# A change to a kernel

A Trainium2 kernel in Tile for eight cores. Each change is traced through the code before it is run; then its result is given, and at the end why.

## The inputs

From the reference program:

~~~python
kernel_name = 'mk_adj_ffn_d1_adj_r2_c0cf47'
_drawn_inputs = setup_float32
def setup_float32(seed: int=0):
    np.random.seed(seed)
    _w = jnp.asarray
    def _rec_inputs():
        import jax
        import jax.numpy as jnp
        _gk = jax.random.key(0)
        x = 7.22e-05 + 1 * jax.random.normal(jax.random.fold_in(_gk, 1), (64, 128, 512), jnp.float32)
        _a = jax.random.bernoulli(jax.random.fold_in(_gk, 2), 0.125, (64, 128, 128))
        _a = jnp.logical_or(_a, jnp.swapaxes(_a, -1, -2))
        _a = jnp.logical_or(_a, jnp.eye(128, dtype=bool))
        _af = _a.astype(jnp.float32)
        _af = _af * jax.random.uniform(jax.random.fold_in(_gk, 3), (64, 128, 128), jnp.float32, 0.05, 4.42607)
        adj = _af
        return (x, adj)
    x, adj = _rec_inputs()
    def _L0_gnn_setup():
        import jax, jax.numpy as jnp
        import numpy as np
        NUM_HEADS = 16
        key = jax.random.key(0)
        ks = jax.random.split(key, 7)
        B, N, D = (16, 256, 512)
        return {'x': jax.random.normal(ks[0], (B, N, D), dtype=jnp.float32), 'spatial_encoding': jax.random.normal(ks[1], (B, N, N), dtype=jnp.float32), 'edge_encoding': jax.random.normal(ks[2], (B, N, N), dtype=jnp.float32), 'Wq': jax.random.normal(ks[3], (D, D), dtype=jnp.float32) * D ** (-0.5), 'Wk': jax.random.normal(ks[4], (D, D), dtype=jnp.float32) * D ** (-0.5), 'Wv': jax.random.normal(ks[5], (D, D), dtype=jnp.float32) * D ** (-0.5), 'Wo': jax.random.normal(ks[6], (D, D), dtype=jnp.float32) * D ** (-0.5)}
    _L0_gnn_all = _L0_gnn_setup()
    _L0_gnn_in = {k: v for k, v in _L0_gnn_all.items() if k in ('Wq', 'Wk', 'Wv', 'Wo')}
    del _L0_gnn_all
    def _L0_ffn_setup():
        import jax, jax.numpy as jnp
        import numpy as np
        B, S, D, E, K = (4, 1024, 512, 8, 2)
        EPS, W_THRES, TEMP = (0.0001, 0.1, 1.0)
        key = jax.random.key(0)
        k1, k2, k3, k4, k5 = jax.random.split(key, 5)
        x = jax.random.normal(k1, (B, S, D), dtype=jnp.float32)
        gate_W = jax.random.normal(k2, (D, E), dtype=jnp.float32) * 0.02
        gate_b = jnp.zeros((E,), dtype=jnp.float32)
        expert_W = jax.random.normal(k3, (E, D, D), dtype=jnp.float32) * 0.02
        expert_b = jnp.zeros((E, D), dtype=jnp.float32)
        return {'x': x, 'gate_W': gate_W, 'gate_b': gate_b, 'expert_W': expert_W, 'expert_b': expert_b}
    _L0_ffn_all = _L0_ffn_setup()
    _L0_ffn_in = {k: v for k, v in _L0_ffn_all.items() if k in ('gate_W', 'gate_b', 'expert_W', 'expert_b')}
    del _L0_ffn_all
    return {'x': x, 'adj': adj, 'L0_gnn_Wq': _L0_gnn_in['Wq'], 'L0_gnn_Wk': _L0_gnn_in['Wk'], 'L0_gnn_Wv': _L0_gnn_in['Wv'], 'L0_gnn_Wo': _L0_gnn_in['Wo'], 'L0_ffn_gate_W': _L0_ffn_in['gate_W'], 'L0_ffn_gate_b': _L0_ffn_in['gate_b'], 'L0_ffn_expert_W': _L0_ffn_in['expert_W'], 'L0_ffn_expert_b': _L0_ffn_in['expert_b']}
def setup_float32(seed=0):
    import zlib
    import numpy as np
    out = dict(_drawn_inputs(seed))
    spreads = {'L0_ffn_gate_b': (0.0, 0.1), 'L0_ffn_expert_b': (0.0, 0.1)}
    factors = {}
    for name, (base, spread) in spreads.items():
        noise = np.random.default_rng([zlib.crc32(name.encode()), seed]).standard_normal(out[name].shape)
        drawn = base * np.exp(spread * noise) if base else spread * noise
        out[name] = jnp.asarray(drawn.astype(out[name].dtype))
    for name, factor in factors.items():
        out[name] = (out[name] * factor).astype(out[name].dtype)
    return out
def setup_inputs():
    return {k: jnp.asarray(v).astype(jnp.bfloat16) for k, v in setup_float32(0).items()}
~~~

## The kernel

This version passes the check below.

~~~python
import numpy as np
import ml_dtypes
from concourse import mybir
import concourse.bass as bass
from concourse.libnrt import (
    PhysicalAddress,
    get_dma_mask_from_physical,
    logical_to_physical_core_id,
)
BF = mybir.dt.bfloat16
F32 = mybir.dt.float32
U32 = mybir.dt.uint32
ALU = mybir.AluOpType
ACT = mybir.ActivationFunctionType
AX = mybir.AxisListType
ENG = mybir.EngineType
NB = 8
EPS = 1e-4
WTH = 0.1
def input_shard_spec():
    m = ("core_a", "core_b", "hbm")
    return {"x": (m, None, None), "adj": (m, None, None)}
def kernel(tc, ins, outs):
    nc = tc.nc
    out = outs[0]
    x, adj = ins["x"], ins["adj"]
    pid_sp = nc.sync.partition_id()
    is0 = pid_sp == 0
    bf = ml_dtypes.bfloat16
    ident_np = np.eye(128, dtype=np.float32).astype(bf)
    sel_np = np.zeros((128, 4, 128), np.float32)
    for i in range(4):
        for g in range(4):
            sel_np[32 * i + g, g, :] = 1.0
    blk_np = np.zeros((128, 32), np.float32)
    for p in range(128):
        blk_np[p, p % 32] = 2.0
    const_np = np.concatenate(
        [ident_np, blk_np.astype(bf), sel_np.reshape(128, 512).astype(bf)], axis=1
    )
    const_d = nc.inline_tensor(const_np)
    with (
        tc.tile_pool(name="cst", bufs=1) as cst,
        tc.tile_pool(name="sb", bufs=2) as sb,
        tc.tile_pool(name="small", bufs=2) as sm,
        tc.tile_pool(name="psS", bufs=1, space=bass.MemoryType.PSUM) as psS,
        tc.tile_pool(name="psM", bufs=1, space=bass.MemoryType.PSUM) as psM,
        tc.tile_pool(name="psF", bufs=1, space=bass.MemoryType.PSUM) as psF,
        tc.tile_pool(name="psT", bufs=1, space=bass.MemoryType.PSUM) as psT,
        tc.tile_pool(name="psO", bufs=1, space=bass.MemoryType.PSUM) as psO,
    ):
        const = cst.tile([128, 672], BF, name="const")
        xs = [cst.tile([128, 2, 512], BF, name=f"xs{p}") for p in range(4)]
        adjs = cst.tile([128, NB, 128], BF, name="adjs")
        adjR = [cst.tile([128, 4, 4, 128], BF, name=f"adjR{h}") for h in range(2)]
        adjT = [None] * NB
        wraw = [cst.tile([128, 4, 512], BF, name=f"wraw{i}") for i in range(3)]
        wraw.append(wraw[0])
        wT = [cst.tile([128, 4, 512], BF, name=f"wT{i}") for i in range(4)]
        ew = [cst.tile([128, 4, 512], BF, name=f"ew{e}") for e in range(8)]
        eb = cst.tile([8, 512], BF, name="eb")
        gw = cst.tile([128, 4, 8], BF, name="gw")
        gb = cst.tile([1, 8], BF, name="gb")
        ones1 = cst.tile([1, 128], BF, name="ones1")
        recv = cst.tile([128, NB, 7, 512], BF, name="recv")
        xnT = [cst.tile([128, 4, 256], BF, name=f"xnT{p}") for p in range(2)] * 2
        QT = [cst.tile([128, 4, 256], BF, name=f"QT{p}") for p in range(3)]
        KT = [cst.tile([128, 4, 256], BF, name=f"KT{p}") for p in range(3)]
        QT.append(QT[0])
        KT.append(KT[0])
        V = [cst.tile([128, 16, 33], BF, name=f"V{b}") for b in range(NB)]
        negm = [cst.tile([128, 4, 32], BF, name=f"negm{i}") for i in range(2)]
        iota8 = cst.tile([128, 8], F32, name="iota8")
        nhalf = cst.tile([128, 2], F32, name="nhalf")
        tph = psT.tile([128, 2, 512], BF, name="tph")
        ob = psO.tile([128, 512], F32, name="ob")
        tn = [0]
        def tp_tile():
            tn[0] += 1
            return tph[:, tn[0] % 2, :]
        ident = const[:, 0:128]
        blk = const[:, 128:160].unsqueeze(1).to_broadcast([128, 4, 32])
        sel = const[:, 160:672].rearrange("p (g m) -> p g m", g=4)
        W = [ins["L0_gnn_Wq"], ins["L0_gnn_Wk"], ins["L0_gnn_Wv"], ins["L0_gnn_Wo"]]
        xr = x.rearrange("(p b) n d -> p n b d", b=2)
        def wload(eng, i):
            eng.dma_start(wraw[i][:], W[i].rearrange("(c p) d -> p c d", p=128))
        nc.sync.dma_start(xs[0][:], xr[0])
        nc.scalar.dma_start(const[:], const_d[:, :])
        wload(nc.sync, 0)
        wload(nc.scalar, 1)
        nc.sync.dma_start(xs[1][:], xr[1])
        nc.sync.dma_start(adjs[:], adj.rearrange("b n m -> n b m"))
        wload(nc.sync, 2)
        nc.sync.dma_start(xs[2][:], xr[2])
        nc.sync.dma_start(xs[3][:], xr[3])
        nc.sync.dma_start(gw[:], ins["L0_ffn_gate_W"].rearrange("(c p) e -> p c e", p=128))
        nc.sync.dma_start(gb[:], ins["L0_ffn_gate_b"].rearrange("(o e) -> o e", o=1))
        nc.sync.dma_start(eb[:], ins["L0_ffn_expert_b"][:, :])
        for e in range(8):
            nc.sync.dma_start(
                ew[e][:], ins["L0_ffn_expert_W"][e].rearrange("(c p) f -> p c f", p=128)
            )
        nc.gpsimd.memset(nhalf[:], -0.5)
        for t in negm:
            nc.vector.memset(t[:], 0.0)
        for b in range(NB):
            nc.gpsimd.memset(V[b][:, :, 32:33], 1.0)
        nc.gpsimd.memset(ones1[:], 1.0)
        nc.gpsimd.iota(iota8[:], pattern=[[1, 8]], base=0, channel_multiplier=0,
                       allow_small_or_imprecise_dtypes=True)
        with tc.collective(
            replica_groups=[list(range(8))], shared_outs=[recv[:]], sems=NB
        ) as cc:
            def ln_stats(srcs, tag):
                n = len(srcs)
                mv = sm.tile([128, n, 2], F32, name="mv", tag="mv" + tag)
                rs = sm.tile([128, n], F32, name="rs", tag="rs" + tag)
                for q, src in enumerate(srcs):
                    st = sm.tile([128, 6], F32, name="bnst", tag="bnst" + tag)
                    nc.vector.bn_stats(st[:], src)
                    nc.vector.bn_aggr(mv[:, q, :], st[:])
                nc.gpsimd.tensor_scalar(rs[:], mv[:, :, 1], 1e-5, None, op0=ALU.add)
                nc.gpsimd.tensor_tensor(rs[:], rs[:], nhalf[:, 0:n], op=ALU.pow)
                return mv, rs
            def ln_apply(dst, src, mv, rs, q):
                nc.vector.tensor_scalar(
                    dst, src, mv[:, q, 0:1], rs[:, q:q + 1],
                    op0=ALU.subtract, op1=ALU.mult,
                )
            def transpose4(dst, src, eng=None):
                ps = tp_tile().rearrange("p (k n) -> p k n", k=4)
                for k in range(4):
                    nc.tensor.transpose(ps[:, k, :], src[:, k * 128:(k + 1) * 128], ident)
                nc.scalar.copy(dst, ps)
            wn = [0]
            def wtrans(i):
                for hf in range(2):
                    ps = psS.tile([128, 2, 512], BF, name="wtp", tag=f"S{wn[0] % 4}")
                    for kk in range(2):
                        kd = 2 * hf + kk
                        for c in range(4):
                            nc.tensor.transpose(
                                ps[:, kk, c * 128:(c + 1) * 128],
                                wraw[i][:, c, kd * 128:(kd + 1) * 128], ident,
                            )
                    if wn[0] % 2:
                        nc.vector.tensor_copy(wT[i][:, 2 * hf:2 * hf + 2, :], ps[:])
                    else:
                        nc.scalar.copy(wT[i][:, 2 * hf:2 * hf + 2, :], ps[:])
                    wn[0] += 1
            def ln1(p):
                mv, rs = ln_stats([xs[p][:, q, :] for q in range(2)], "a")
                xns = []
                for q in range(2):
                    xn = sb.tile([128, 512], BF, name="xn", tag="xn")
                    ln_apply(xn[:], xs[p][:, q, :], mv, rs, q)
                    xns.append(xn)
                return [
                    (lambda q=q: transpose4(xnT[p][:, :, q * 128:(q + 1) * 128], xns[q]))
                    for q in range(2)
                ]
            def mm_tile(tag=None):
                if tag is None:
                    return psM.tile([128, 512], F32, name="mm", tag="mm")
                return psS.tile([128, 512], F32, name="mms", tag=tag)
            def proj_qk(p, i, oo, tag=None, dve=False):
                ps = mm_tile(tag)
                for q in range(2):
                    o = 2 * oo + q
                    for k in range(4):
                        nc.tensor.matmul(
                            ps[:, q * 256:(q + 1) * 256],
                            wT[i][:, k, o * 128:(o + 1) * 128],
                            xnT[p][:, k, :], start=(k == 0), stop=(k == 3),
                        )
                d = (QT, KT)[i][p][:, 2 * oo:2 * oo + 2, :]
                pr = ps[:].rearrange("p (q t) -> p q t", q=2)
                if dve:
                    nc.vector.tensor_scalar(
                        d, pr, 512.0 ** -0.5 if i == 0 else 1.0, None, op0=ALU.mult)
                else:
                    nc.scalar.activation(
                        d, pr, ACT.Copy, scale=512.0 ** -0.5 if i == 0 else 1.0)
            def proj_v(b, tag=None):
                ps = mm_tile(tag)
                p, q = divmod(b, 2)
                for k in range(4):
                    nc.tensor.matmul(
                        ps[:], xnT[p][:, k, q * 128:(q + 1) * 128], wT[2][:, k, :],
                        start=(k == 0), stop=(k == 3),
                    )
                nc.scalar.copy(V[b][:, :, 0:32], ps[:].rearrange("p (h d) -> p h d", h=16))
            def proj(p):
                r = []
                for i in range(2):
                    for oo in range(2):
                        r.append(lambda i=i, oo=oo: proj_qk(p, i, oo))
                for q in range(2):
                    r.append(lambda q=q: proj_v(2 * p + q))
                return r
            def adj_t(b, tag=None):
                ps = mm_tile(tag)
                for j in range(4):
                    for i in range(4):
                        nc.tensor.matmul(
                            ps[32 * i:32 * i + 32, j * 128:(j + 1) * 128],
                            adjs[:, b, 32 * j:32 * j + 32], ident,
                            start=True, stop=True, tile_position=(0, 32 * i),
                            skip_group_check=True,
                        )
                adjT[b] = sb.tile([128, 4, 128], BF, name="adjT", tag="adjT", bufs=3)
                nc.scalar.copy(adjT[b][:].rearrange("p j n -> p (j n)"), ps[:])
            def adj_r(hf, j, tag=None):
                ps = mm_tile(tag)
                for i in range(4):
                    nc.tensor.matmul(
                        ps[32 * i:32 * i + 32, :], ident[:, 32 * j:32 * j + 32],
                        adjs[:, 4 * hf:4 * hf + 4, :].rearrange("p b m -> p (b m)"),
                        start=True, stop=True, tile_position=(0, 32 * i),
                        skip_group_check=True,
                    )
                nc.scalar.copy(adjR[hf][:, j].rearrange("p b m -> p (b m)"), ps[:])
            def score_mm(T, b, bias, lh, rh, nmT=None):
                p, q = divmod(b, 2)
                ts = slice(q * 128, (q + 1) * 128)
                for j in range(4):
                    for i in range(4):
                        r = slice(32 * i, 32 * i + 32)
                        nc.tensor.matmul(
                            T[i][:, :, 32 * j:32 * j + 32], bias[r, j, :], blk[r],
                            start=(j == 0), stop=True, tile_position=(32 * i, 0),
                            skip_group_check=(j > 0),
                        )
                for g in range(4):
                    for i in range(4):
                        r = slice(32 * i, 32 * i + 32)
                        nc.tensor.matmul(
                            T[i][:, g, :], lh[p][r, g, ts], rh[p][r, g, ts],
                            start=False, stop=True, tile_position=(32 * i, 0),
                            skip_group_check=True,
                        )
                if nmT is not None:
                    for g in range(4):
                        for i in range(4):
                            r = slice(32 * i, 32 * i + 32)
                            nc.tensor.matmul(
                                T[i][:, g, :], sel[r, g, :], nmT[r, :],
                                start=False, stop=True, tile_position=(32 * i, 0),
                                skip_group_check=True,
                            )
            def score_tiles(name):
                return [psS.tile([128, 4, 128], F32, name=f"{name}{i}", tag=f"S{i}")
                        for i in range(4)]
            def scores(b):
                S = score_tiles("S")
                score_mm(S, b, adjT[b], QT, KT)
                for i in range(4):
                    nc.vector.tensor_reduce(
                        negm[b % 2][:, i, 0:4], S[i][:], axis=AX.X, op=ALU.max, negate=True
                    )
            def max_t(b):
                ps = tp_tile()[:, 0:128]
                nc.tensor.transpose(
                    ps, negm[b % 2][:].rearrange("p a c -> p (a c)"), ident)
                nmT = sb.tile([128, 128], BF, name="nmT", tag="nmT")
                nc.scalar.copy(nmT[:], ps)
                return nmT
            def scores_t(b, nmT):
                ST = score_tiles("ST")
                score_mm(ST, b, adjR[b // 4][:, :, b % 4, :], KT, QT, nmT)
                PT = []
                for i in range(4):
                    t = sb.tile([128, 4, 128], BF, name="PT", tag=f"PT{i}")
                    nc.scalar.activation(t[:], ST[i][:], ACT.Exp)
                    PT.append(t)
                return PT
            def pv(b, PT, hf, oN):
                nm = negm[b % 2]
                o = ob[:, 0:264].rearrange("p (i g d) -> p i g d", i=2, g=4)
                for ii in range(2):
                    for g in range(4):
                        h = 4 * g + 2 * hf + ii
                        nc.tensor.matmul(
                            o[:, ii, g, :], PT[2 * hf + ii][:, g, :], V[b][:, h, :],
                            start=True, stop=True,
                        )
                rr = sm.tile([128, 2, 4], F32, name="rr", tag="rr")
                mk = sm.tile([128, 2, 4], F32, name="mk", tag="mk")
                nc.vector.reciprocal(rr[:], o[:, :, :, 32])
                nc.vector.scalar_tensor_tensor(
                    mk[:], o[:, :, :, 32], 128.0, nm[:, 2 * hf:2 * hf + 2, 0:4],
                    op0=ALU.not_equal, op1=ALU.logical_or,
                )
                nc.vector.tensor_tensor(rr[:], rr[:], mk[:], op=ALU.mult)
                nc.vector.tensor_tensor(
                    oN[:, :, 2 * hf:2 * hf + 2, :].rearrange("p g i d -> p i g d"),
                    o[:, :, :, 0:32],
                    rr[:].unsqueeze(3).to_broadcast([128, 2, 4, 32]), op=ALU.mult,
                )
            def out_proj(b, oT):
                ps = mm_tile()
                for k in range(4):
                    nc.tensor.matmul(ps[:], oT[:, k, :], wT[3][:, k, :],
                                     start=(k == 0), stop=(k == 3))
                x2 = sb.tile([128, 512], BF, name="x2", tag="x2")
                nc.vector.tensor_tensor(x2[:], ps[:], xs[b // 2][:, b % 2, :], op=ALU.add)
                mv, rs = ln_stats([x2[:]], "b")
                x2n = sb.tile([128, 512], BF, name="x2n", tag="x2n")
                ln_apply(x2n[:], x2[:], mv, rs, 0)
                return x2, x2n
            def gate_mm(x2T):
                gp = ob[:, 264:272]
                nc.tensor.matmul(gp, ones1[:], gb[:], start=True, stop=False)
                for k in range(4):
                    nc.tensor.matmul(gp, x2T[:, k, :], gw[:, k, :],
                                     start=False, stop=(k == 3))
                return gp
            def gate(gp):
                s = sm.tile([128, 8], F32, name="s", tag="s")
                nc.vector.tensor_scalar(s[:], gp, EPS, None, op0=ALU.max)
                t8 = sm.tile([128, 8], F32, name="t8", tag="t8")
                i8 = sm.tile([128, 8], U32, name="i8", tag="i8")
                nc.vector.max(t8[:], s[:])
                d8 = sm.tile([128, 8], F32, name="d8", tag="d8")
                nc.vector.tensor_scalar(d8[:], t8[:], t8[:, 0:1], None, op0=ALU.subtract)
                e8 = sm.tile([128, 8], F32, name="e8", tag="e8")
                es = sm.tile([128, 1], F32, name="es", tag="es")
                nc.scalar.activation(e8[:], d8[:], ACT.Exp, accum_out=es[:])
                nc.vector.max_index(i8[:], t8[:], s[:])
                oh = sm.tile([128, 2, 8], F32, name="oh", tag="oh")
                nc.vector.tensor_tensor(
                    oh[:], iota8[:].unsqueeze(1).to_broadcast([128, 2, 8]),
                    i8[:, 0:2].unsqueeze(2).to_broadcast([128, 2, 8]), op=ALU.is_equal)
                ri = sm.tile([128, 1], F32, name="ri", tag="ri")
                nc.vector.reciprocal(ri[:], es[:])
                w2 = sm.tile([128, 2], F32, name="w2", tag="w2")
                wt = sm.tile([128, 1], F32, name="wt", tag="wt")
                nc.vector.tensor_scalar(w2[:], e8[:, 0:2], ri[:], WTH, op0=ALU.mult, op1=ALU.max)
                nc.vector.scalar_tensor_tensor(
                    wt[:], w2[:, 0:1], w2[:, 1:2], w2[:, 0:1], op0=ALU.add, op1=ALU.bypass)
                rt = sm.tile([128, 1], F32, name="rt", tag="rt")
                nc.vector.reciprocal(rt[:], wt[:])
                nc.vector.tensor_scalar(w2[:], w2[:], rt[:], 0.5, op0=ALU.mult, op1=ALU.mult)
                c1 = sm.tile([128, 8], F32, name="c1", tag="c1")
                cb = sm.tile([128, 8], BF, name="cb", tag="cb")
                nc.vector.tensor_scalar(c1[:], oh[:, 0, :], w2[:, 0:1], None, op0=ALU.mult)
                nc.vector.scalar_tensor_tensor(
                    cb[:], oh[:, 1, :], w2[:, 1:2], c1[:], op0=ALU.mult, op1=ALU.add)
                return cb
            def comb_scale(cb, x2T):
                ct = tp_tile()[0:8, 0:128]
                nc.tensor.transpose(ct, cb[:], ident)
                cT = sb.tile([8, 128], BF, name="cT", tag="cT")
                nc.scalar.copy(cT[:], ct)
                xe = []
                for hf in range(2):
                    ps = mm_tile()
                    for q in range(4):
                        e = 4 * hf + q
                        nc.tensor.matmul(
                            ps[:, q * 128:(q + 1) * 128],
                            cb[:, e:e + 1].to_broadcast([128, 128]), ident,
                            start=True, stop=True)
                    cB = sb.tile([128, 4, 128], BF, name="cB", tag="cB")
                    nc.scalar.copy(cB[:].rearrange("p e n -> p (e n)"), ps[:])
                    t = sb.tile([128, 4, 4, 128], BF, name="xe", tag=f"xe{hf}")
                    nc.vector.tensor_tensor(
                        t[:], x2T[:].unsqueeze(1).to_broadcast([128, 4, 4, 128]),
                        cB[:].unsqueeze(2).to_broadcast([128, 4, 4, 128]), op=ALU.mult)
                    xe.append(t)
                return cT, xe
            def ffn(b, x2, cT, xe):
                st = {}
                def piece(e):
                    if e == 0:
                        st["ps"] = psF.tile([128, 512], F32, name="ff", tag="ff")
                        nc.tensor.matmul(st["ps"][:], cT[:], eb[:], start=True, stop=False)
                    ps = st["ps"]
                    for k in range(4):
                        nc.tensor.matmul(
                            ps[:], xe[e // 4][:, e % 4, k, :], ew[e][:, k, :],
                            start=False, stop=(e == 7 and k == 3))
                    if e == 7:
                        ot = sb.tile([128, 512], BF, name="ot", tag="ot")
                        nc.vector.tensor_tensor(ot[:], ps[:], x2[:], op=ALU.add)
                        nc.sync.dma_start(out[b], ot[:])
                        send(b, ot)
                return [lambda e=e: piece(e) for e in range(8)]
            def rank0_store(b):
                nc.sync.dma_start(
                    out.rearrange("(r b) n d -> n b r d", r=8)[:, b, 1:8, :],
                    recv[:, b], cond=is0, cond_hint=True,
                )
            def send(b, ot):
                for arm in tc.SwitchCoreId([ENG.Pool], n=256):
                    r = arm.logical % 8
                    base = arm.logical - r
                    node = arm.node_id_4 & 1
                    dst = logical_to_physical_core_id(base, node, trn_type="TRN2")
                    if r == 0:
                        if b > 0:
                            if b == 1:
                                cc.wait_entry_barrier(synchronizes=[recv[:]])
                            tot = 0
                            for q in range(1, 8):
                                src = logical_to_physical_core_id(
                                    base + q, node, trn_type="TRN2")
                                tot += bin(get_dma_mask_from_physical(src, dst)).count("1")
                            cc.wait_inc(cc.sems[b - 1], tot, acquire=[recv[:, b - 1]])
                    elif b < NB:
                        me = arm.pa.phys
                        pa = PhysicalAddress.from_phys(dst)
                        cc.remote_dma(
                            recv[:, b, r - 1, :], ot[:], remote_sem=cc.sems[b],
                            pid=pa.pnc, routing_id=pa.rid,
                            dma_engine_mask=get_dma_mask_from_physical(me, dst),
                        )
                if b > 0:
                    rank0_store(b - 1)
            fill = []
            def filler(n):
                for _ in range(n):
                    if fill:
                        fill.pop(0)()
            tr = ln1(0)
            wtrans(0)
            for f in tr:
                f()
            tr1 = ln1(1)
            proj_qk(0, 0, 0, "S2")
            proj_qk(0, 0, 1, "S3", dve=True)
            wtrans(1)
            proj_qk(0, 1, 0, "S0")
            proj_qk(0, 1, 1, "S1", dve=True)
            adj_t(0, "S2")
            fill += [lambda j=j: adj_r(0, j) for j in range(4)]
            wload(nc.sync, 3)
            wtrans(2)
            proj_v(0, "S0")
            proj_v(1, "S1")
            fill += [lambda: adj_t(1)] + tr1 + proj(1)
            prev = None
            for b in range(NB):
                scores(b)
                x2T = None
                if prev is not None:
                    x2T = sb.tile([128, 4, 128], BF, name="x2T", tag="x2T")
                    transpose4(x2T[:], prev[2])
                filler(4 if b == 0 else 2)
                if prev is not None:
                    gp = gate_mm(x2T)
                nmT = max_t(b)
                if prev is not None:
                    cb = gate(gp)
                filler(2)
                PT = scores_t(b, nmT)
                filler(2)
                oN = sb.tile([128, 4, 4, 32], BF, name="oN", tag="oN")
                pv(b, PT, 0, oN)
                if prev is not None:
                    cT, xe = comb_scale(cb, x2T)
                pv(b, PT, 1, oN)
                filler(2)
                oT = sb.tile([128, 4, 128], BF, name="oT", tag="oT")
                transpose4(oT[:], oN[:].rearrange("p g i d -> p (g i d)"))
                if prev is not None:
                    fill += ffn(b - 1, prev[1], cT, xe)
                if b == 0:
                    wtrans(3)
                filler(1)
                x2, x2n = out_proj(b, oT)
                if b in (0, 2):
                    p = b // 2 + 2
                    tr = ln1(p)
                    fill[:0] = tr + proj(p)
                if b < NB - 2:
                    fill.insert(0, lambda bb=b + 2: adj_t(bb))
                filler(2)
                if b in (0, 1, 3):
                    filler(max(0, len(fill) - (6 if b else 0)))
                if b == 2:
                    fill += [lambda j=j: adj_r(1, j) for j in range(4)]
                prev = (b, x2, x2n)
            x2T = sb.tile([128, 4, 128], BF, name="x2T", tag="x2T")
            filler(4)
            transpose4(x2T[:], prev[2])
            gp = gate_mm(x2T)
            filler(2)
            cb = gate(gp)
            filler(len(fill))
            cT, xe = comb_scale(cb, x2T)
            fill += ffn(NB - 1, prev[1], cT, xe)
            filler(8)
            send(NB, None)
~~~

## The check

Each version is built for the chip and then run in the instruction-level simulator with its race detector on. The run must end, and the outputs must be finite and agree with the reference within bounds. A version can fail by a data race, a semaphore race, a deadlock, NaN or inf, wrong values, a read of memory that it has not written, or a refusal by the build. The simulator fills memory that was never written with NaN and refuses most reads of bytes that still belong to an earlier tile. Tile gives a tile its slot at its first write; tiles of one tag take their slots in the order in which the code first writes them, while other ready work may be reordered; a deadlock over slots is found when the kernel is built. The race detector takes semaphore waits and drains, with what follows from them, as order. Queue order serves between TensorE's matmuls and transposes, except in the row-tile case below; on another engine it does not order a compute instruction's write after an earlier compute instruction's read, whatever the distance. It also counts as data races, when nothing orders them, two engines on one PSUM bank and 32-partition quadrant, reads included; two matmuls from different row tiles of one tiling mode into one bank and quadrant; and two Pool instructions in which different Q7 cores both read or both write the same 16 partitions, the cores being counted from each operand's start partition. A wait on an engine's compute instruction covers its earlier compute instructions. Most reads of SBUF or PSUM bytes last written under another tensor's name are refused, padding included.

## Change 1, to the kernel above

~~~diff
--- before.py
+++ after.py
@@ -15,6 +15,10 @@
 AX = mybir.AxisListType
 ENG = mybir.EngineType
 NB = 8
+NS = 6
+NT = NS * 2 + 7
+CAP = NS
+I32 = mybir.dt.int32
 EPS = 1e-4
 WTH = 0.1
 def input_shard_spec():
@@ -39,6 +43,20 @@
         [ident_np, blk_np.astype(bf), sel_np.reshape(128, 512).astype(bf)], axis=1
     )
     const_d = nc.inline_tensor(const_np)
+    tri_np = np.concatenate(
+        [np.triu(np.ones((128, 128), np.float32), 1), np.ones((128, 128), np.float32)], axis=1
+    ).astype(bf)
+    tri_d = nc.inline_tensor(tri_np)
+    tl = np.arange(NT, dtype=np.float32)
+    row = np.concatenate([
+        np.tile(128.0 * np.arange(CAP), 8),
+        np.repeat(tl, 8),
+        128.0 * CAP * np.arange(8),
+        tl,
+    ]).astype(np.float32)
+    cf_np = np.tile(row, (128, 1))
+    cf_d = nc.inline_tensor(cf_np)
+    NCF = row.shape[0]
     with (
         tc.tile_pool(name="cst", bufs=1) as cst,
         tc.tile_pool(name="sb", bufs=2) as sb,
@@ -57,12 +75,22 @@
         wraw = [cst.tile([128, 4, 512], BF, name=f"wraw{i}") for i in range(3)]
         wraw.append(wraw[0])
         wT = [cst.tile([128, 4, 512], BF, name=f"wT{i}") for i in range(4)]
-        ew = [cst.tile([128, 4, 512], BF, name=f"ew{e}") for e in range(8)]
+        ew = cst.tile([128, 4, 8 * 512], BF, name="ew")
+        tri = cst.tile([128, 256], BF, name="tri")
+        cf = cst.tile([128, NCF], F32, name="cf")
+        zero = cst.tile([128, 512], BF, name="zero")
+        cum = [cst.tile([128, 8], BF, name=f"cum{i}") for i in range(NS)]
+        ohk = cst.tile([128, NS, 2, 8], F32, name="ohk")
+        posk = cst.tile([128, NS, 2], F32, name="posk")
+        wk = cst.tile([128, NS, 2], F32, name="wk")
+        xb = [cst.tile([128, 512], F32, name=f"xb{i}") for i in range(NS)]
         eb = cst.tile([8, 512], BF, name="eb")
         gw = cst.tile([128, 4, 8], BF, name="gw")
         gb = cst.tile([1, 8], BF, name="gb")
         ones1 = cst.tile([1, 128], BF, name="ones1")
-        recv = cst.tile([128, NB, 7, 512], BF, name="recv")
+        recv = nc.dram_tensor("recv", [NB, 7, 128, 512], BF)
+        xd = nc.dram_tensor("xd", [8 * CAP * 128, 512], BF)
+        yd = nc.dram_tensor("yd", [NT * 128, 512], BF)
         xnT = [cst.tile([128, 4, 256], BF, name=f"xnT{p}") for p in range(2)] * 2
         QT = [cst.tile([128, 4, 256], BF, name=f"QT{p}") for p in range(3)]
         KT = [cst.tile([128, 4, 256], BF, name=f"KT{p}") for p in range(3)]
@@ -94,14 +122,23 @@
         wload(nc.sync, 2)
         nc.sync.dma_start(xs[2][:], xr[2])
         nc.sync.dma_start(xs[3][:], xr[3])
+        nc.sync.dma_start(tri[:], tri_d[:, :])
+        nc.sync.dma_start(cf[:], cf_d[:, :])
         nc.sync.dma_start(gw[:], ins["L0_ffn_gate_W"].rearrange("(c p) e -> p c e", p=128))
         nc.sync.dma_start(gb[:], ins["L0_ffn_gate_b"].rearrange("(o e) -> o e", o=1))
         nc.sync.dma_start(eb[:], ins["L0_ffn_expert_b"][:, :])
         for e in range(8):
             nc.sync.dma_start(
-                ew[e][:], ins["L0_ffn_expert_W"][e].rearrange("(c p) f -> p c f", p=128)
+                ew[:, :, e * 512:(e + 1) * 512],
+                ins["L0_ffn_expert_W"][e].rearrange("(c p) f -> p c f", p=128),
+            )
+        for e in range(8):
+            nc.sync.dma_start(
+                xd[e * CAP * 128:(e + 1) * CAP * 128, :].rearrange("(c p) d -> p c d", p=128),
+                zero[:].unsqueeze(1).to_broadcast([128, CAP, 512]),
             )
         nc.gpsimd.memset(nhalf[:], -0.5)
+        nc.gpsimd.memset(zero[:], 0.0)
         for t in negm:
             nc.vector.memset(t[:], 0.0)
         for b in range(NB):
@@ -110,7 +147,7 @@
         nc.gpsimd.iota(iota8[:], pattern=[[1, 8]], base=0, channel_multiplier=0,
                        allow_small_or_imprecise_dtypes=True)
         with tc.collective(
-            replica_groups=[list(range(8))], shared_outs=[recv[:]], sems=NB
+            replica_groups=[list(range(8))], shared_outs=[recv[:, :, :, :]], sems=NB
         ) as cc:
             def ln_stats(srcs, tag):
                 n = len(srcs)
@@ -347,12 +384,158 @@
                 nc.vector.tensor_scalar(c1[:], oh[:, 0, :], w2[:, 0:1], None, op0=ALU.mult)
                 nc.vector.scalar_tensor_tensor(
                     cb[:], oh[:, 1, :], w2[:, 1:2], c1[:], op0=ALU.mult, op1=ALU.add)
-                return cb
-            def comb_scale(cb, x2T):
+                return cb, oh, w2
+            def comb_t(cb):
                 ct = tp_tile()[0:8, 0:128]
                 nc.tensor.transpose(ct, cb[:], ident)
                 cT = sb.tile([8, 128], BF, name="cT", tag="cT")
                 nc.scalar.copy(cT[:], ct)
+                return cT
+            thr = cf[:, 0:8 * CAP].rearrange("p (e t) -> p e t", e=8)
+            tcon = cf[:, 8 * CAP:8 * CAP + 8 * NT].rearrange("p (t e) -> p t e", e=8)
+            reg0 = cf[:, 8 * CAP + 8 * NT:8 * CAP + 8 * NT + 8]
+            tlin = cf[:, 8 * CAP + 8 * NT + 8:NCF]
+            scat = []
+            def route(b, oh, w2, x2n, x2, cT):
+                ohs = sm.tile([128, 8], BF, name="ohs", tag="ohs")
+                nc.vector.tensor_tensor(ohs[:], oh[:, 0, :], oh[:, 1, :], op=ALU.add)
+                nc.gpsimd.tensor_copy(ohk[:, b], oh[:])
+                nc.gpsimd.tensor_copy(wk[:, b], w2[:])
+                pp = ob[:, 272:280]
+                nc.tensor.matmul(pp, tri[:, 0:128], ohs[:], start=True, stop=(b == 0))
+                if b > 0:
+                    nc.tensor.matmul(pp, tri[:, 128:256], cum[b - 1][:], start=False, stop=True)
+                    nc.gpsimd.tensor_tensor(cum[b][:], cum[b - 1][:], ohs[:], op=ALU.add)
+                else:
+                    nc.gpsimd.tensor_copy(cum[b][:], ohs[:])
+                pf = sm.tile([128, 8], F32, name="pf", tag="pf")
+                nc.vector.tensor_tensor(pf[:], pp, reg0, op=ALU.add)
+                pm = sm.tile([128, 2, 8], F32, name="pm", tag="pm")
+                nc.vector.tensor_tensor(
+                    pm[:], oh[:], pf[:].unsqueeze(1).to_broadcast([128, 2, 8]), op=ALU.mult)
+                nc.vector.tensor_reduce(posk[:, b, :], pm[:], axis=AX.X, op=ALU.add)
+                ix = sm.tile([128, 2], U32, name="ix", tag="ix")
+                nc.vector.tensor_copy(ix[:], posk[:, b, :])
+                for j in range(2):
+                    i = nc.gpsimd.indirect_dma_start(
+                        out=xd[:, :],
+                        out_offset=bass.IndirectOffsetOnAxis(ap=ix[:, j:j + 1], axis=0),
+                        in_=x2n[:], in_offset=None,
+                    )
+                    for q in scat:
+                        tc.declare_no_dep(i.ins, q.ins, reason="distinct rows")
+                    scat.append(i)
+                ps = mm_tile()
+                nc.tensor.matmul(ps[:], cT[:], eb[:], start=True, stop=True)
+                nc.vector.tensor_tensor(xb[b][:], ps[:], x2[:], op=ALU.add)
+            def tile_map():
+                tot = ob[:, 280:288]
+                nc.tensor.matmul(tot, tri[:, 128:256], cum[NS - 1][:], start=True, stop=True)
+                tt = cst.tile([128, 8], F32, name="tt")
+                nc.vector.tensor_copy(tt[:], tot)
+                c1 = cst.tile([128, 8, CAP], F32, name="mc1")
+                nc.vector.tensor_tensor(
+                    c1[:], tt[:].unsqueeze(2).to_broadcast([128, 8, CAP]), thr, op=ALU.is_gt)
+                nt = cst.tile([128, 8], F32, name="nt")
+                nc.vector.tensor_reduce(nt[:], c1[:], axis=AX.X, op=ALU.add)
+                one8 = cst.tile([128, 8], F32, name="one8")
+                nc.vector.memset(one8[:], 1.0)
+                end = cst.tile([128, 8], F32, name="end")
+                nc.vector.tensor_tensor_scan(end[:], one8[:], nt[:], 0.0,
+                                             op0=ALU.mult, op1=ALU.add)
+                le = cst.tile([128, NT, 8], F32, name="le")
+                nc.vector.tensor_tensor(
+                    le[:], end[:].unsqueeze(1).to_broadcast([128, NT, 8]), tcon, op=ALU.is_le)
+                et = cst.tile([128, NT], F32, name="et")
+                nc.vector.tensor_reduce(et[:], le[:], axis=AX.X, op=ALU.add)
+                nc.vector.tensor_tensor(
+                    le[:], le[:], nt[:].unsqueeze(1).to_broadcast([128, NT, 8]), op=ALU.mult)
+                bt = cst.tile([128, NT], F32, name="bt")
+                nc.vector.tensor_reduce(bt[:], le[:], axis=AX.X, op=ALU.add)
+                nc.vector.tensor_scalar(et[:], et[:], 7.0, None, op0=ALU.min)
+                eo = cst.tile([128, NT], I32, name="eo")
+                nc.vector.tensor_scalar(eo[:], et[:], 512.0, None, op0=ALU.mult)
+                rw = cst.tile([128, NT], F32, name="rw")
+                nc.vector.tensor_tensor(rw[:], tlin, bt[:], op=ALU.subtract)
+                nc.vector.scalar_tensor_tensor(
+                    rw[:], et[:], float(CAP), rw[:], op0=ALU.mult, op1=ALU.add)
+                ro = cst.tile([128, NT], I32, name="ro")
+                nc.vector.tensor_scalar(ro[:], rw[:], 8.0 * CAP - 1, 128.0,
+                                        op0=ALU.min, op1=ALU.mult)
+                sh = cst.tile([128, 8], F32, name="sh")
+                nc.vector.tensor_tensor(sh[:], end[:], nt[:], op=ALU.subtract)
+                nc.vector.scalar_tensor_tensor(
+                    sh[:], sh[:], 128.0, reg0, op0=ALU.mult, op1=ALU.subtract)
+                pm = cst.tile([128, NS * 2, 8], F32, name="pmk")
+                nc.vector.tensor_tensor(
+                    pm[:], ohk[:].rearrange("p b j e -> p (b j) e"),
+                    sh[:].unsqueeze(1).to_broadcast([128, NS * 2, 8]), op=ALU.mult)
+                yp = cst.tile([128, NS * 2], F32, name="yp")
+                nc.vector.tensor_reduce(yp[:], pm[:], axis=AX.X, op=ALU.add)
+                yi = cst.tile([128, NS * 2], U32, name="yi")
+                nc.vector.tensor_tensor(
+                    yi[:], yp[:], posk[:].rearrange("p b j -> p (b j)"), op=ALU.add)
+                return eo, ro, yi
+            def tile_loads(ro):
+                xg = []
+                for t in range(NT):
+                    r = nc.sync.value_load(ro[0:1, t:t + 1], min_val=0,
+                                           max_val=(8 * CAP - 1) * 128)
+                    g = sb.tile([128, 512], BF, name="xg", tag="xg", bufs=NT)
+                    d = nc.sync.dma_start(g[:], xd[bass.ds(r, 128), :])
+                    for q in scat:
+                        tc.add_manual_dep(
+                            d.ins, q.ins.name,
+                            mybir.DependencyInfo(mybir.DependencyClass.Sync,
+                                                 mybir.DependencyReason.DATA),
+                            reason="rows placed")
+                    xg.append(g)
+                return xg
+            def tile_pieces(eo, xg):
+                xgT = {}
+                def tr(t):
+                    xgT[t] = sb.tile([128, 4, 128], BF, name="xgT", tag="xgT", bufs=3)
+                    transpose4(xgT[t][:], xg[t])
+                def mm(t):
+                    ev = nc.tensor.value_load(eo[0:1, t:t + 1], min_val=0, max_val=7 * 512)
+                    if t % 2:
+                        ps = psF.tile([128, 512], F32, name="ff", tag="ff")
+                    else:
+                        ps = mm_tile()
+                    for k in range(4):
+                        nc.tensor.matmul(ps[:], xgT[t][:, k, :], ew[:, k, bass.ds(ev, 512)],
+                                         start=(k == 0), stop=(k == 3))
+                    y = sb.tile([128, 512], BF, name="y", tag="y", bufs=4)
+                    if t % 2:
+                        nc.scalar.copy(y[:], ps[:])
+                    else:
+                        nc.vector.tensor_copy(y[:], ps[:])
+                    nc.sync.dma_start(yd[t * 128:(t + 1) * 128, :], y[:])
+                r = [lambda: tr(0)]
+                for t in range(NT):
+                    if t + 1 < NT:
+                        r.append(lambda t=t: (tr(t + 1), mm(t)))
+                    else:
+                        r.append(lambda t=t: mm(t))
+                return r
+            def collect(b, yi):
+                g = []
+                for j in range(2):
+                    t = sb.tile([128, 512], BF, name="yg", tag=f"yg{j}", bufs=3)
+                    nc.gpsimd.indirect_dma_start(
+                        out=t[:], out_offset=None, in_=yd[:, :],
+                        in_offset=bass.IndirectOffsetOnAxis(
+                            ap=yi[:, 2 * b + j:2 * b + j + 1], axis=0),
+                    )
+                    g.append(t)
+                nc.vector.scalar_tensor_tensor(
+                    xb[b][:], g[0][:], wk[:, b, 0:1], xb[b][:], op0=ALU.mult, op1=ALU.add)
+                ot = sb.tile([128, 512], BF, name="ot", tag="ot", bufs=4)
+                nc.vector.scalar_tensor_tensor(
+                    ot[:], g[1][:], wk[:, b, 1:2], xb[b][:], op0=ALU.mult, op1=ALU.add)
+                nc.sync.dma_start(out[b], ot[:])
+                send(b, ot)
+            def comb_scale(cb, x2T):
                 xe = []
                 for hf in range(2):
                     ps = mm_tile()
@@ -369,7 +552,7 @@
                         t[:], x2T[:].unsqueeze(1).to_broadcast([128, 4, 4, 128]),
                         cB[:].unsqueeze(2).to_broadcast([128, 4, 4, 128]), op=ALU.mult)
                     xe.append(t)
-                return cT, xe
+                return xe
             def ffn(b, x2, cT, xe):
                 st = {}
                 def piece(e):
@@ -379,18 +562,18 @@
                     ps = st["ps"]
                     for k in range(4):
                         nc.tensor.matmul(
-                            ps[:], xe[e // 4][:, e % 4, k, :], ew[e][:, k, :],
+                            ps[:], xe[e // 4][:, e % 4, k, :], ew[:, k, e * 512:(e + 1) * 512],
                             start=False, stop=(e == 7 and k == 3))
                     if e == 7:
-                        ot = sb.tile([128, 512], BF, name="ot", tag="ot")
+                        ot = sb.tile([128, 512], BF, name="ot", tag="ot", bufs=4)
                         nc.vector.tensor_tensor(ot[:], ps[:], x2[:], op=ALU.add)
                         nc.sync.dma_start(out[b], ot[:])
                         send(b, ot)
                 return [lambda e=e: piece(e) for e in range(8)]
             def rank0_store(b):
                 nc.sync.dma_start(
-                    out.rearrange("(r b) n d -> n b r d", r=8)[:, b, 1:8, :],
-                    recv[:, b], cond=is0, cond_hint=True,
+                    out.rearrange("(r b) n d -> b r n d", r=8)[b, 1:8],
+                    recv[b], cond=is0, cond_hint=True,
                 )
             def send(b, ot):
                 for arm in tc.SwitchCoreId([ENG.Pool], n=256):
@@ -401,18 +584,18 @@
                     if r == 0:
                         if b > 0:
                             if b == 1:
-                                cc.wait_entry_barrier(synchronizes=[recv[:]])
+                                cc.wait_entry_barrier(synchronizes=[recv[:, :, :, :]])
                             tot = 0
                             for q in range(1, 8):
                                 src = logical_to_physical_core_id(
                                     base + q, node, trn_type="TRN2")
                                 tot += bin(get_dma_mask_from_physical(src, dst)).count("1")
-                            cc.wait_inc(cc.sems[b - 1], tot, acquire=[recv[:, b - 1]])
+                            cc.wait_inc(cc.sems[b - 1], tot, acquire=[recv[b - 1]])
                     elif b < NB:
                         me = arm.pa.phys
                         pa = PhysicalAddress.from_phys(dst)
                         cc.remote_dma(
-                            recv[:, b, r - 1, :], ot[:], remote_sem=cc.sems[b],
+                            recv[b, r - 1], ot[:], remote_sem=cc.sems[b],
                             pid=pa.pnc, routing_id=pa.rid,
                             dma_engine_mask=get_dma_mask_from_physical(me, dst),
                         )
@@ -441,6 +624,19 @@
             proj_v(1, "S1")
             fill += [lambda: adj_t(1)] + tr1 + proj(1)
             prev = None
+            maps = []
+            def prep(prev, gp, x2T):
+                cb, oh, w2 = gate(gp)
+                cT = comb_t(cb)
+                if prev[0] < NS:
+                    route(prev[0], oh, w2, prev[2], prev[1], cT)
+                    if prev[0] == NS - 1:
+                        eo, ro, yi = tile_map()
+                        xg = tile_loads(ro)
+                        fill.extend(tile_pieces(eo, xg))
+                        fill.append(lambda: [collect(b, yi) for b in range(NS)])
+                    return None
+                return cb, cT
             for b in range(NB):
                 scores(b)
                 x2T = None
@@ -451,21 +647,22 @@
                 if prev is not None:
                     gp = gate_mm(x2T)
                 nmT = max_t(b)
+                pr = None
                 if prev is not None:
-                    cb = gate(gp)
+                    pr = prep(prev, gp, x2T)
                 filler(2)
                 PT = scores_t(b, nmT)
                 filler(2)
                 oN = sb.tile([128, 4, 4, 32], BF, name="oN", tag="oN")
                 pv(b, PT, 0, oN)
-                if prev is not None:
-                    cT, xe = comb_scale(cb, x2T)
+                if pr is not None:
+                    xe = comb_scale(pr[0], x2T)
                 pv(b, PT, 1, oN)
                 filler(2)
                 oT = sb.tile([128, 4, 128], BF, name="oT", tag="oT")
                 transpose4(oT[:], oN[:].rearrange("p g i d -> p (g i d)"))
-                if prev is not None:
-                    fill += ffn(b - 1, prev[1], cT, xe)
+                if pr is not None:
+                    fill += ffn(b - 1, prev[1], pr[1], xe)
                 if b == 0:
                     wtrans(3)
                 filler(1)
@@ -487,9 +684,9 @@
             transpose4(x2T[:], prev[2])
             gp = gate_mm(x2T)
             filler(2)
-            cb = gate(gp)
+            pr = prep(prev, gp, x2T)
             filler(len(fill))
-            cT, xe = comb_scale(cb, x2T)
-            fill += ffn(NB - 1, prev[1], cT, xe)
+            xe = comb_scale(pr[0], x2T)
+            fill += ffn(NB - 1, prev[1], pr[1], xe)
             filler(8)
             send(NB, None)
~~~

### Trace

1. Hunks, in order.
- Constants `NS=6`, `NT=19`, `CAP=6`, `I32`.
- `tri_d`, `cf_d` inline tables.
- `ew` becomes one tile; new `cst` tiles `tri`, `cf`, `zero`, `cum`, `ohk`, `posk`, `wk`, `xb`; `recv` moves to DRAM; new DRAM `xd`, `yd`.
- Loads of `tri` and `cf`; `ew` loads re-sliced; eight DMAs copy `zero` into `xd`; a Pool memset of `zero` is added.
- `shared_outs` is re-indexed.
- `gate` returns `oh`, `w2`; new `comb_t`, `route`, `tile_map`, `tile_loads`, `tile_pieces`, `collect`; `ob` columns 272:288; tags `xg`, `xgT`, `y`, `yg0`, `yg1`; `ot` gets 4 buffers.
- `ffn` slices `ew`; `rank0_store` and `send` use DRAM `recv`.
- `prep` and the loop send batches 0..5 to routing and 6..7 to the dense path.

2. Tables. `row` holds 48 + 152 + 8 + 19 = 227 floats, so `NCF` is 227. `thr` is 0:48, `tcon` 48:200, `reg0` 200:208, `tlin` 208:227. The slices agree with the concatenation.

3. Space. `recv` frees 8·7·512·2 = 57344 bytes per partition. The large additions are `xb` 12288, `xg` 19456, `xgT` 3072, `y` 4096, `yg` 6144, two more `ot` 2048, `zero` 1024, `cf` 908 and `tri` 512, about 49.5 KB, plus a few KB of small tiles. The total shrinks. No PSUM tile is added, so eight banks remain; `ob` uses columns up to 288 of 512.

4. Initial DMAs: who writes each source before its first read? `tri` and `cf` come from inline tensors, and `ew` from an input. The `xd` fill reads `zero[:].unsqueeze(1).to_broadcast([128, CAP, 512])`, and its shape `[128, 6, 512]` matches `xd[e*768:(e+1)*768]` viewed as `p c d`. For e = 0 rows 0..767 are written, for e = 4 rows 3072..3839, for e = 7 rows 5376..6143. Together they cover all of `xd`.

5. Who wrote `zero`? The allocation `zero = cst.tile([128, 512], BF, name="zero")` writes nothing. The only write is `nc.gpsimd.memset(zero[:], 0.0)`. In the new text this line follows `nc.gpsimd.memset(nhalf[:], -0.5)`, which itself follows the loop of eight `nc.sync.dma_start(xd[...], zero...)`. So the code's order is eight reads, then the first write.

6. Can dependency tracking turn that round? Dependencies are taken from accesses in the order the code issues them. When the first `xd` DMA is traced, `zero` has no earlier writer, so no read-after-write edge exists. When the memset is traced, eight readers precede it, so its edge is a write after reads: it must wait for the DMAs rather than the reverse. The tile also receives its slot only at its first write, and the DMAs come before that. No later line writes `zero`, and no line before the loop does. The suspicion stands: the source is read unwritten, on every core and every schedule. If such a read were let through, NaN would go into `xd`.

7. The other initial constants: `iota8`, `nhalf`, `ones1` and `V[b][:, :, 32:33]` are still set before the loop that uses them, and `negm` is set before `scores`. Only `zero` has the inverted order.

8. `route`, trip b = 0: `tri[:, 0:128]` is strictly upper triangular, so `pp[t, e]` counts earlier tokens of expert e, and the start/stop flags make a group of one. `cum[0]` is copied from `ohs`. At b = 3 the ones block adds `cum[2]`, whose per-partition counts are at most 6 and exact in bf16. At b = 5 `cum[5]` is written, which `tile_map` reads as `cum[NS - 1]`. Pool touches only SBUF here; `pp` is read by VectorE with `reg0`, one PSUM input, which is legal.

9. Scatters. Rows are `reg0 + pos`. An expert receives at most 768 rows when a token's two choices are distinct, and `CAP*128` = 768, so regions do not overlap. `declare_no_dep` drops the order between scatters, which is safe if the rows differ. Whether two tied clamped logits could give the same index depends on `max_index`, unchanged here and not settled by the printed lines. The loads from `xd` get a sync dependency on every entry of `scat`.

10. `tile_map`. 1536 placed rows in eight experts need at most 12 + 7 = 19 tiles, which is `NT`. For a used tile, `et` counts experts whose `end` is at or below t, `bt` is their tile sum, and `rw = 6·et + t − bt`. For an unused tile `et` is clamped to 7 and `rw` to 47, so `ro` is at most 6016 and the 128-row read ends at 6144, inside `xd`. `eo` is at most 3584, so `ew[:, k, ds(ev, 512)]` ends at 4096. `yi` is tile start times 128 plus position, inside 2432 rows, and every `yd` tile is written.

11. Fill order with the lighter list. After b = 0 the list is empty; after b = 2 it holds one transpose, six projections and four `adj_r`; at b = 3 nine pops leave two `adj_r`; after `adj_t(5)` is inserted and two more pops, `adj_r(1, 3)` remains. At b = 4 it is popped by the `filler(2)` before `scores_t(4)`. `adj_t(7)` is popped in b = 6 before `prep`. That `prep` appends 20 pieces and `collect`; nine pops in b = 6 and eleven in b = 7 run the 20 pieces. `collect` then runs in the tail `filler(4)`, ahead of `ffn(6)`'s pieces, so `send` is called for 0..5, 6, 7, 8 in order.

12. Slots. `xgT` has three buffers for two live tiles; `xg` has 19 for 19 tiles; `ff` holds one odd tile at a time and `ffn(6)` starts after the last. No cycle appears.

13. Receive path. `rank0_store(b)` copies `recv[b]`, shape `[7, 128, 512]`, to an output slice of the same shape, after `cc.wait_inc(..., acquire=[recv[b - 1]])` for the matching index. The Trainium skill's DMA page gives the full semaphore count as the proof of landing, and the expected total still comes from the same masks. This step closes.

14. Weighing. The routing arithmetic, bounds, fill order and space hold. The fault is the eight `xd` fills reading `zero` ahead of its memset. It is certain, sits near the start of the program and precedes every other doubt. The likeliest report is a read of unwritten memory; the build stopping on a tile without a slot, or NaN reaching `xd`, are less likely forms of the same fault.

Verdict before the run: it reads memory that it has not written, or goes out of bounds (chance of passing: 4 in 100).

### Result

The version read memory that it had not written, or went out of bounds.

~~~text
concourse.bass_interp.WorkerFailure: Worker process crashed during simulation: 1 (exit code 1), 2 (exit code 1), 3 (exit code 1), 4 (exit code 1), 5 (exit code 1), 6 (exit code 1), 7 (exit code 1), 8 (exit code 1)
Worker 1 raised RuntimeError: Attempt to read data for sbuf tensor zero_141 (id: 24) accessed memory that's uninitialized
(The other workers' errors are in this exception's `raised`, and on stderr.)
~~~

## Trying a fix

Steps 5 and 6 found this fault. The message's `zero_141` (id 24), reported by worker 1 with all eight workers down, is the tile `zero` read by the `xd` fills. The memset has to be traced before that loop; only its place is wrong.

~~~diff
--- before.py
+++ after.py
@@ -133,4 +133,5 @@
                 ins["L0_ffn_expert_W"][e].rearrange("(c p) f -> p c f", p=128),
             )
+        nc.gpsimd.memset(zero[:], 0.0)
         for e in range(8):
             nc.sync.dma_start(
@@ -139,5 +140,4 @@
             )
         nc.gpsimd.memset(nhalf[:], -0.5)
-        nc.gpsimd.memset(zero[:], 0.0)
         for t in negm:
             nc.vector.memset(t[:], 0.0)
~~~

With the memset first, all eight fills get a read-after-write edge on `zero`, whose 128 by 512 elements are all written. No space or count changes. The crash came before the routing could show anything, so the unordered scatters into `xd`, the register-held offsets and the DRAM `recv` are untested. The indices and slot counts hold on paper, which leaves the odds somewhat above even. Chance of passing: 57 in 100.

The patched version passed the check.

The run confirms the cure: with the memset issued ahead of the fill loop, the fills wait for it, and the check passes. The two hunks, its new place and the removal of the late one, were tested together, so neither is proven alone. The patch gives up no part of the change and adds no order beyond the dependency that the fills need. The patched version was not run on a chip.

## Why change 1 failed

The rule is the check's own: a DMA like these fills may not read memory before it is written. Tile builds its dependencies from accesses in the order in which the code issues them, so a write issued after its readers can only wait for them. Before the change neither the tile nor the fills existed.

A chip would copy whatever bytes SBUF held into `xd`. The loads take whole 128-row tiles, but `collect` fetches only rows at positions that `route` filled, and, for finite bytes, each row of a tile's product depends only on its own token; whether a stale NaN would stay in its row through `transpose4`, a matmul with `ident`, is not settled here. By the code, stale padding rows would go into `yd` rows that nobody collects. Harm to the outputs is therefore not shown.

The trace in hindsight. The verdict before the run was right. Steps 5 and 6 decided it. Step 3's listed items sum to 49548 bytes, so its figure holds. Step 11 is false where it says that `adj_t(7)` is popped in b = 6 before `prep`: it is inserted at the front of `fill` at the end of b = 5, and the `filler(2)` that follows pops it there. The pops that it counts for b = 6 and b = 7 are unaffected. Step 9 left ties in `max_index` open, and the printed lines do not settle them. The patched version differs from the failing one only in the place of one line, so slots, bounds, routing and the receive path passed the simulator as printed.

To carry over. When a change adds a tile, check that the code issues a write of every byte to be read before the first read of it, whether the reader is a DMA or an engine, because Tile turns a later write into one that waits for the read.
